# A change to a kernel

A Trainium2 kernel in raw Bass. Each change is traced through the code before it is run; then its result is given, and at the end why.

## The inputs

From the reference program:

~~~python
kernel_name = 'mk_hybrid_d1_jaxref_r8_b0eea7'
~~~

The reference program's inputs, by name, type and shape:

~~~text
L0_attn_a_x: float32 [4, 1024, 128]
L0_attn_a_Wv: float32 [128, 256]
L0_attn_a_bv: float32 [256]
L0_attn_a_Wg: float32 [128, 256]
L0_attn_a_bg: float32 [256]
L0_attn_a_Win: float32 [128, 128]
L0_attn_a_bin_: float32 [128]
L0_attn_a_Wout: float32 [256, 128]
L0_attn_a_bout: float32 [128]
L0_attn_a_g_qq: float32 [128]
L0_attn_a_b_qq: float32 [128]
L0_attn_a_g_qk: float32 [128]
L0_attn_a_b_qk: float32 [128]
L0_attn_a_g_lq: float32 [128]
L0_attn_a_b_lq: float32 [128]
L0_attn_a_g_lk: float32 [128]
L0_attn_a_b_lk: float32 [128]
L0_attn_b_q_w: float32 [16, 64, 128]
L0_attn_b_q_b: float32 [16, 1, 64]
L0_attn_b_k_w: float32 [16, 64, 128]
L0_attn_b_k_b: float32 [16, 1, 64]
L0_attn_b_v_w: float32 [16, 64, 128]
L0_attn_b_v_b: float32 [16, 1, 64]
L0_attn_b_l_w: float32 [128, 1024]
L0_attn_b_l_b: float32 [1, 128]
L0_ffn_Wr: float32 [128, 8]
L0_ffn_W1: float32 [8, 128, 512]
L0_ffn_b1: float32 [8, 512]
L0_ffn_W2: float32 [8, 512, 128]
L0_ffn_b2: float32 [8, 128]
~~~

## The kernel

This version passes the check below. Parts that the changes do not touch are left out, as marked.

~~~python
from contextlib import ExitStack
import concourse.bass as bass
from concourse import mybir
F32 = mybir.dt.float32
F32R = mybir.dt.float32r
BF16 = mybir.dt.bfloat16
U32 = mybir.dt.uint32
I32 = mybir.dt.int32
ALU = mybir.AluOpType
ACT = mybir.ActivationFunctionType
X_AXIS = mybir.AxisListType.X
P = 128
B = 4
S = 1024
T = S // P
HALF = 512
GROUP = 32
INNER = 256
EH = INNER // P
E = 8
CAP = int(S / E * 1.25)
HID = 512
HC = HID // P
SLOTS = E * CAP
ST = SLOTS // P
HEADS = 16
HD = 64
PAIRS = HEADS // 2
EPS = 1e-5
NEWTON = 3
SKIPPED = float(4 * B * SLOTS)
WQ, WQ2, WK, WV = 0, P, 2 * P, 3 * P
def bass_hybrid(nc, x, wv, bv, wg, win, wout, bout, cols_a, wr, w1, b1, w2, b2, wqkv, bqk, bvv, wl, bl, out):
    with ExitStack() as keep:
        def sb(name, shape, dt=F32, stack=keep):
            return stack.enter_context(nc.sbuf_tensor(name, shape, dt))
        def sem(name):
            return keep.enter_context(nc.semaphore(name))
        bank = keep.enter_context(nc.psum_tensor("bank", [P, 8, HALF], F32))
        xres = sb("xres", [P, B * T, P])
        xhat = sb("xhat", [P, T, P])
        xhat_r = sb("xhat_r", [P, T, P])
        xT = sb("xT", [P, S])
        xT_r = sb("xT_r", [P, S])
        ident = sb("ident", [P, P])
        stats = sb("stats", [P, B * T, 6])
        meanvar = sb("meanvar", [P, B * T, 2])
        rstd = sb("rstd", [P, B * T])
        half_var = sb("half_var", [P, B * T])
        varp = sb("varp", [P, B * T])
        newton = sb("newton", [P, B * T])
        shift = sb("shift", [P, B * T])
        magic = sb("magic", [P, B * T], I32)
        warm = sb("warm", [P, 1])
        warmed = sem("warmed")
        w1_sb = sb("w1_sb", [P, E, HID])
        w2_sb = sb("w2_sb", [P, E, HC, P])
        b1_sb = sb("b1_sb", [P, E * HC])
        b2_sb = sb("b2_sb", [P, E])
        wr_sb = sb("wr_sb", [P, E])
        before = sb("before", [P, P], BF16)
        ones = sb("ones", [P, P], BF16)
        rev = sb("rev", [P, E])
        rowbase = sb("rowbase", [P, B, E])
        slot_no = sb("slot_no", [P, CAP])
        bl_sb = sb("bl_sb", [P, P])
        bout_sb = sb("bout_sb", [P, P])
        wl_sb = sb("wl_sb", [P, PAIRS, P])
        bqk_sb = sb("bqk_sb", [P, PAIRS, 3])
        bvv_sb = sb("bvv_sb", [P, PAIRS, P])
        wqkv_sb = sb("wqkv_sb", [P, PAIRS, 4 * P])
        xslots = nc.dram_tensor("xslots", [B * SLOTS, P], F32, kind="Internal").ap()
        owners = nc.dram_tensor("owners", [B * SLOTS, 2], F32, kind="Internal").ap()
        yslots = nc.dram_tensor("yslots", [B * SLOTS, P], F32, kind="Internal").ap()
        load_x0 = [sem("load_x00"), sem("load_x01")]
        load_x = sem("load_x")
        load_a = sem("load_a")
        load_w = sem("load_w")
        load_f = sem("load_f")
        load_r = sem("load_r")
        load_c = sem("load_c")
        a_split = sem("a_split")
        c_bias = sem("c_bias")
        consts = sem("consts")
        magic_set = sem("magic_set")
        pool_step = sem("pool_step")
        dve_step = sem("dve_step")
        zeroed = sem("zeroed")
        la_xhat, la_tr, la_xT, la_hi, la_lo = (sem(n) for n in ("la_xhat", "la_tr", "la_xT", "la_hi", "la_lo"))
# ... lines 90 to 95 stand in the diff
        a_feat, a_vbias, a_u, a_at = sem("a_feat"), sem("a_vbias"), sem("a_u"), sem("a_at")
        a_state, a_gated, a_res = sem("a_state"), sem("a_gated"), sem("a_res")
        f_lg, f_pos, f_str, f_h, f_y, f_ytr = (sem(n) for n in ("f_lg", "f_pos", "f_str", "f_h", "f_y", "f_ytr"))
        f_sub, f_exp, f_m, f_idx = sem("f_sub"), sem("f_exp"), sem("f_m"), sem("f_idx")
        f_kept = sem("f_kept")
        f_plc = sem("f_plc")
        f_xs, f_ha, f_ya, f_ys = (sem(n) for n in ("f_xs", "f_ha", "f_ya", "f_ys"))
        f_sc, f_ld, f_st, f_comb = (sem(n) for n in ("f_sc", "f_ld", "f_st", "f_comb"))
        f_ga = [sem("f_ga0"), sem("f_ga1")]
        f_gq = [sem(f"f_gq{q}") for q in range(4)]
        f_gb = [sem("f_gb0"), sem("f_gb1")]
        c_dup = [sem("c_dup0"), sem("c_dup1")]
        c_first, c_second = ([sem(f"{n}{h}") for h in range(2)] for n in ("c_first", "c_second"))
        c_proj, c_hi, c_pev = (sem(n) for n in ("c_proj", "c_hi", "c_pev"))
        c_low, c_high, c_phalf, g_half = sem("c_low"), sem("c_high"), sem("c_phalf"), sem("g_half")
        c_qk, c_max, c_exp, c_vs, c_av = (sem(n) for n in ("c_qk", "c_max", "c_exp", "c_vs", "c_av"))
        c_ctx = [sem("c_ctx0"), sem("c_ctx1")]
        c_out, c_res = sem("c_out"), sem("c_res")
        m_xhat, m_tr, m_xT = (sem(n) for n in ("m_xhat", "m_tr", "m_xT"))
        g_full, g_free, g_xhat, g_exp, g_chosen, g_idx = (sem(n) for n in ("g_full", "g_free", "g_xhat", "g_exp", "g_chosen", "g_idx"))
        g_sc, g_ld, g_st, g_comb = (sem(n) for n in ("g_sc", "g_ld", "g_st", "g_comb"))
        g_ga = [sem("g_ga0"), sem("g_ga1")]
        g_late = sem("g_late")
        la_warm, la_half = sem("la_warm"), sem("la_half")
        t_hi, t_lo, t_oh = sem("t_hi"), sem("t_lo"), sem("t_oh")
        t_own, t_ld, t_w, t_sum, t_res = (sem(n) for n in ("t_own", "t_ld", "t_w", "t_sum", "t_res"))
        t_rows, t_ahi, t_alo = sem("t_rows"), sem("t_ahi"), sem("t_alo")
        stored = sem("stored")
        waits = sem("waits")
        def hold(engine, s, value):
            engine.wait_ge(s, value)
            engine.sem_inc(waits, 1)
        class Steps:
            def __init__(self, engine, s):
                self.engine, self.sem, self.n = engine, s, 0
            def wait(self):
                self.engine.wait_ge(self.sem, self.n)
            def done(self, ins):
                self.n = self.n + 1
                ins.then_inc(self.sem, 1)
            def then(self, ins):
                self.done(ins)
                self.wait()
        per_row = {
            a_xproj: 2, a_gproj: 4, a_vproj: 4, a_lktr: 2, a_sq: 2, a_sl: 2, a_kv: 4, a_o: 4, a_out: 2,
            a_xs: 2, a_gs: 4, a_v: 4, a_lkt: 2, a_usq: 2, a_feat: 3, a_lq: 1, a_vbias: 4, a_u: 2, a_at: 2, a_state: T - 1,
            a_gated: 4, a_res: 2,
            f_lg: 1, f_pos: 1, f_str: 3, f_h: E, f_y: E, f_ytr: 3, f_sub: 1, f_exp: 1, f_m: 1, f_idx: 1,
            f_xs: 3, f_ha: E, f_ya: E, f_ys: 3, f_ld: 16, f_st: 16, f_comb: 2 * T,
        }
        LN_ROUTE, LN_MAIN, LN_NEXT, LN_BESIDE = 0, 5, 2, 4
        N_ROUTE, N_MAIN = T, [3 * T, 3 * T, 0, 2 * T]
        def shift_vector(v, step, c0, done, n=T):
            c = slice(c0, c0 + n)
            step.wait()
            nc.vector.scalar_tensor_tensor(out=shift[:, c], in0=meanvar[:, c, 0], scalar=-1.0, in1=rstd[:, c],
                                           op0=ALU.mult, op1=ALU.mult).then_inc(done, 1)
        def a_stats_vector(v, step, row):
            stats_vector(v, step, N_MAIN[row], row, range(T))
            aggr_vector(v, step, N_MAIN[row])
        RSTD_PIECES = 3 + 3 * NEWTON
        def rstd_piece(v, step, c0, n, i):
            c = slice(c0, c0 + n)
            y, z = rstd[:, c], newton[:, c]
            step.wait()
            if i == 0:
                step.done(nc.vector.tensor_scalar(varp[:, c], meanvar[:, c, 1], EPS, None, ALU.add))
            elif i == 1:
                step.done(nc.vector.tensor_scalar(half_var[:, c], varp[:, c], -0.5, None, ALU.mult))
                step.done(nc.vector.tensor_scalar(z.bitcast(I32), varp[:, c].bitcast(I32), 1, None, ALU.arith_shift_right))
            elif i == 2:
                step.done(nc.vector.tensor_tensor(y.bitcast(I32), magic[:, c], z.bitcast(I32), ALU.subtract))
            elif i % 3 == 0:
                step.done(nc.vector.tensor_tensor(z, y, y, ALU.mult))
            elif i % 3 == 1:
                step.done(nc.vector.tensor_tensor(z, z, half_var[:, c], ALU.mult))
            else:
                step.done(nc.vector.scalar_tensor_tensor(out=y, in0=z, scalar=1.5, in1=y, op0=ALU.add, op1=ALU.mult))
        def second_rstd_piece(v, step, i):
            if i == RSTD_PIECES:
# ... lines 176 to 224 left out
        def xT_scalar(a, row, bk):
            for h in range(2):
                c = slice(h * HALF, (h + 1) * HALF)
# ... lines 228 to 230 left out
                nc.scalar.activation(xT_hi[:, c], xT[:, c], ACT.Copy).then_inc(la_hi, 1)
        def xT_lo_vector(v, row):
            for h in range(2):
                c = slice(h * HALF, (h + 1) * HALF)
                v.wait_ge(la_hi, 2 * row + h + 1)
                nc.vector.tensor_tensor(xT_lo[:, c], xT[:, c], xT_hi[:, c].bitcast(F32), ALU.subtract).then_inc(la_lo, 1)
# ... lines 237 to 250 left out
        def route_turn_scalar(a, k, bk):
            for h in range(2):
                a.wait_ge(lf_tr, 2 * k + h + 1)
                nc.scalar.activation(xT_r[:, h * HALF:(h + 1) * HALF], bank[:, bk + h, :], ACT.Copy).then_inc(lf_xT, 1)
        def cols(i, n=P):
            return slice(i * n, (i + 1) * n)
# ... lines 257 to 264 left out
        nmax, rsum, rinv, rk = (sb(n, [P, T], stack=stage_f) for n in ("nmax", "rsum", "rinv", "rk"))
# ... lines 266 to 279 left out
        POS_A, POS_F = (5, HALF - T * E), (1, 0)
# ... lines 281 to 323 left out
        def experts_tensor(pe, m, beside, residual=None, turned=TR, begun=False, following=None):
# ... lines 325 to 354 left out
            if following is not None:
# ... lines 356 to 358 left out
            for bk, lo, hi in turned if following is None else TR_AHEAD:
# ... lines 360 to 386 left out
        def first_norm_scalar(a):
            def beside(e):
                if e == E:
                    for h in range(2):
                        c = slice(h * HALF, (h + 1) * HALF)
# ... lines 392 to 448 left out
        def choose_vector(v, step, m):
# ... lines 450 to 456 left out
            for k in range(2):
# ... lines 458 to 460 left out
                step.then(nc.vector.tensor_reduce(rk[:], key[:], X_AXIS, ALU.max))
                step.then(nc.vector.tensor_tensor(oh[:, k], key[:], over_e(rk[:]), ALU.is_equal))
# ... lines 463 to 530 left out
        def scatter_in_attention(p, m, next_row=None):
            r = m + 2
            hold(p, f_idx, m + 1)
            hold(p, a_vproj, 4 * r + 4)
            scatter(p, m, [0])
            hold(p, a_lktr, 2 * r + 2)
            scatter(p, m, [1])
            hold(p, a_sq, 2 * r + 2)
            scatter(p, m, [2])
            for h in range(2):
                hold(p, a_sl, 2 * r + h + 1)
                scatter(p, m, [3 + h])
            for k in range(2):
                hold(p, a_kv, 4 * r + 2 * k + 1)
                scatter(p, m, [5 + k])
            for k in range(4):
                hold(p, a_o, 4 * r + k + 1)
                scatter(p, m, [7 + k])
                if k == 1 and next_row is not None:
                    bias_gpsimd(p, next_row)
            for h in range(2):
                hold(p, a_out, 2 * r + h + 1)
                scatter(p, m, [11 + h])
        def scatter_in_next(p, m):
            r = m + 3
            hold(p, a_xproj, 2 * r + 2)
            scatter(p, m, [13])
            for k in range(2):
                hold(p, a_gproj, 4 * r + 2 * k + 2)
                scatter(p, m, [14 + k])
        def beside_expert(p, i):
            hold(p, f_h, E + i + 1)
        def gather(p, step, m, b):
            hold(p, f_comb, 2 * T * m)
            step.then(nc.gpsimd.tensor_copy(row_g[:].rearrange("p k t -> p (k t)"),
                                            row_ring[:, bass.ds(b, 1), :].rearrange("p a c -> p (a c)")))
            hold(p, f_st, 16 * (m + 1))
            for q in range(4):
                for k in range(2):
                    beside_expert(p, 11 + 2 * q + k)
                    for t in (2 * q, 2 * q + 1):
                        nc.gpsimd.indirect_dma_start(out=yg[:, k, t, :], out_offset=None, in_=yslots[:, :],
                                                     in_offset=bass.IndirectOffsetOnAxis(ap=row_g[:, k, t:t + 1], axis=0),
                                                     bounds_check=B * SLOTS - 1, oob_is_err=False).then_inc(f_gq[q], 16)
        def load_slots(sp, m, b):
            hold(sp, f_st, 16 * m)
            hold(sp, f_sc, 256 * m)
            sp.dma_start(slots_sb[:], xslots[bass.ds(b * SLOTS, SLOTS), :].rearrange("(i p) c -> p i c", p=P)).then_inc(f_ld, 16)
        def store_slots(sp, m, b):
            hold(sp, f_ys, 3 * (m + 1))
            sp.dma_start(yslots[bass.ds(b * SLOTS, SLOTS), :].rearrange("(i p) c -> p i c", p=P), slots_sb[:]).then_inc(f_st, 16)
        stage_a = ExitStack()
        xhat_r1 = sb("xhat_r1", [P, T, P], stack=stage_a)
        xT_hi, xT_lo = (sb(n, [P, S], F32R, stack=stage_a) for n in ("xT_hi", "xT_lo"))
        wa_sb = sb("wa_sb", [P, P + 2 * INNER], stack=stage_a)
        wa_hi, wa_lo = (sb(n, [P, P + 2 * INNER], F32R, stack=stage_a) for n in ("wa_hi", "wa_lo"))
        WG, WVA = P, P + INNER
        wout_sb = sb("wout_sb", [P, EH, P], stack=stage_a)
        bv_sb = sb("bv_sb", [P, INNER], stack=stage_a)
        ca = sb("ca", [P, 11], stack=stage_a)
        m_quad = sb("m_quad", [P, P], stack=stage_a)
        m_lin = sb("m_lin", [P, P], stack=stage_a)
        base = sb("base", [P, S], stack=stage_a)
        qqT, qkT, lqT, lkT = (sb(n, [P, S], stack=stage_a) for n in ("qqT", "qkT", "lqT", "lkT"))
        gateT = sb("gateT", [P, EH, S], stack=stage_a)
        vact = sb("vact", [P, T, INNER], stack=stage_a)
        lk = sb("lk", [P, T, P], stack=stage_a)
        relu_m = sb("relu_m", [P, S], stack=stage_a)
        attnT = sb("attnT", [P, S], stack=stage_a)
        state = sb("state", [P, T, INNER], stack=stage_a)
        V_BANK = [6, 7, 0, 1]
        KV_BANK = [6, 6, 7, 7, 4, 4, 5]
        slots2, slots3 = (buf[:].rearrange("p t c -> p (t c)")[:, 0:SLOTS].rearrange("p (i c) -> p i c", c=P) for buf in (vact, state))
        def a_tensor(pe, row, route=None, places=None, turn=False, slots=None):
            r = row + 1
            for h in range(2):
                pe.wait_ge(la_hi, 2 * row + h + 1)
                x_hi, x_lo, o = xT_hi[:, cols(h, HALF)], xT_lo[:, cols(h, HALF)], bank[:, 1 - h, :]
                nc.tensor.matmul(o, wa_hi[:, 0:P], x_hi, start=True, stop=False)
                nc.tensor.matmul(o, wa_lo[:, 0:P], x_hi, start=False, stop=False)
                pe.wait_ge(la_lo, 2 * row + h + 1)
# ... lines 612 to 622 stand in the diff
                else:
                    pe.wait_ge(a_xs, 2 * r + 2)
                for t in range(4 * half, 4 * half + 4):
                    x_hi, x_lo, o = xT_hi[:, cols(t)], xT_lo[:, cols(t)], bank[:, V_BANK[t // 2], cols(t % 2, INNER)]
                    nc.tensor.matmul(o, x_hi, wa_hi[:, WVA:], start=True, stop=False)
                    nc.tensor.matmul(o, x_hi, wa_lo[:, WVA:], start=False, stop=False)
                    ins = nc.tensor.matmul(o, x_lo, wa_hi[:, WVA:], start=False, stop=True)
                    if t % 2:
                        ins.then_inc(a_vproj, 1)
            gate(1)
            if places is not None:
                positions(pe, places + 1, POS_A)
            values(0)
            if places is not None:
                pe.wait_ge(f_kept, places + 1)
            gate(0)
            values(1)
            pe.wait_ge(a_gs, 4 * r + 4)
            pe.wait_ge(a_feat, 3 * r + 1)
            for t in range(T):
                ins = nc.tensor.transpose(bank[:, 4 + t // 4, cols(t % 4)], lkT[:, cols(t)], ident[:])
                if t % 4 == 3:
                    ins.then_inc(a_lktr, 1)
            pe.wait_ge(a_feat, 3 * r + 3)
            for t in range(T):
                ins = nc.tensor.matmul(bank[:, 2 + t // 4, cols(t % 4)], qkT[:, cols(t)], qqT[:, cols(t)],
                                       start=True, stop=True)
                if t % 4 == 3:
                    ins.then_inc(a_sq, 1)
            pe.wait_ge(a_lq, r + 1)
            pe.wait_ge(a_vbias, 4 * r + 4)
            for t in range(T):
                ins = nc.tensor.matmul(bank[:, t // 4, cols(t % 4)], lkT[:, cols(t)], lqT[:, cols(t)],
                                       start=True, stop=True)
                if t % 4 == 3:
                    ins.then_inc(a_sl, 1)
            pe.wait_ge(a_v, 4 * r + 4)
            pe.wait_ge(a_lkt, 2 * r + 2)
            for t in range(T - 1):
                ins = nc.tensor.matmul(bank[:, KV_BANK[t], cols(t % 2, INNER)], lk[:, t, :], vact[:, t, :],
                                       start=True, stop=True)
                if t % 2 or t == T - 2:
                    ins.then_inc(a_kv, 1)
            pe.wait_ge(a_at, 2 * r + 2)
            for e in range(EH):
                for t in range(T):
                    o = bank[:, (2 if e == 0 else 0) + t // 4, cols(t % 4)]
                    ins = nc.tensor.matmul(o, vact[:, t, cols(e)], attnT[:, cols(t)], start=True, stop=(t == 0))
                    if t > 0:
                        if e == 0:
                            pe.wait_ge(a_state, 7 * r + t)
                        ins = nc.tensor.matmul(o, state[:, t, cols(e)], lqT[:, cols(t)], start=False, stop=True)
                    if t % 4 == 3:
                        ins.then_inc(a_o, 1)
                if e == 0 and route is not None:
                    route_turn_tensor(pe, route, LN_BESIDE)
            if turn:
                pe.wait_ge(a_gated, 4 * r + 2)
                a_turn_tensor(pe, row + 1, LN_NEXT)
            if route is not None:
                pe.wait_ge(load_r, 16)
                logits_tensor(pe, route, 5)
            if slots is not None:
                pe.wait_ge(a_state, 7 * (r + 1))
                pe.wait_ge(a_gated, 4 * r + 2)
                slots_tensor(pe, slots, slots_sb, TR)
            pe.wait_ge(a_gated, 4 * r + 4)
            for t in range(T):
                for e in range(EH):
                    ins = nc.tensor.matmul(bank[:, 6 + t // 4, cols(t % 4)], gateT[:, e, cols(t)], wout_sb[:, e, :],
                                           start=(e == 0), stop=(e == EH - 1))
                if t % 4 == 3:
                    ins.then_inc(a_out, 1)
        def a_scalar(a, row, route=None, turn=False):
            r = row + 1
            for h in range(2):
                a.wait_ge(a_xproj, 2 * r + h + 1)
                nc.scalar.activation(base[:, cols(h, HALF)], bank[:, 1 - h, :], ACT.Silu, bias=ca[:, 2:3]).then_inc(a_xs, 1)
            for n, e in enumerate((1, 0)):
                for h in range(2):
                    a.wait_ge(a_gproj, 4 * r + 2 * n + h + 1)
                    nc.scalar.activation(gateT[:, e, cols(h, HALF)], bank[:, 4 - 2 * e + h, :], ACT.Silu,
# ... lines 705 to 714 left out
            for h in range(2):
                a.wait_ge(a_u, 2 * r + h + 1)
                nc.scalar.activation(relu_m[:, cols(h, HALF)], relu_m[:, cols(h, HALF)], ACT.Square).then_inc(a_usq, 1)
            if route is not None:
# ... lines 719 to 721 left out
            if route is not None:
# ... lines 723 to 725 left out
            if route is not None:
# ... lines 727 to 735 left out
        def a_vector(v, step, row, route=None, places=None):
            r = row + 1
            def beside(i):
                if route is not None:
# ... lines 740 to 747 left out
            if places is not None:
                kept_vector(v, step, places + 1, POS_A)
            if route is not None:
# ... lines 751 to 766 left out
            for h in range(2):
                v.wait_ge(a_sq, 2 * r + h + 1)
                nc.vector.scalar_tensor_tensor(
                    out=relu_m[:, cols(h, HALF)].rearrange("p (t c) -> p t c", c=P),
# ... lines 771 to 774 left out
            for h in range(2):
                v.wait_ge(a_sl, 2 * r + h + 1)
                step.done(nc.vector.tensor_tensor(
                    attnT[:, cols(h, HALF)].rearrange("p (t c) -> p t c", c=P),
# ... lines 779 to 781 left out
            for h in range(2):
                v.wait_ge(a_usq, 2 * r + h + 1)
                nc.vector.tensor_tensor(attnT[:, cols(h, HALF)], relu_m[:, cols(h, HALF)], attnT[:, cols(h, HALF)],
# ... lines 785 to 799 left out
            for e in range(EH):
                if e == 1 and row == 1:
                    a_stats_vector(v, step, 3)
                for h in range(2):
                    v.wait_ge(a_o, 4 * r + 2 * e + h + 1)
                    nc.vector.tensor_tensor(gateT[:, e, cols(h, HALF)], bank[:, (2 if e == 0 else 0) + h, :],
                                            gateT[:, e, cols(h, HALF)], ALU.mult).then_inc(a_gated, 1)
            if row == 0:
                a_stats_vector(v, step, 2)
            if route is not None:
# ... lines 810 to 812 left out
            if route is not None:
# ... lines 814 to 837 left out
        def rows(h):
            return slice(h * HD, (h + 1) * HD)
# ... lines 840 to 858 left out
        def project(pe, pi, k, bk):
# ... lines 860 to 867 left out
            if k < 4:
                c = (WK, WK, WQ, WQ2)[k]
                for h in range(2):
                    ins = nc.tensor.matmul(bank[rows(h), bk, :], wqkv_sb[:, row, c + h * HD:c + (h + 1) * HD], xT_c[:, cols(k % 2, HALF)],
                                           start=True, stop=True)
            else:
                for t in range(4):
                    for h in range(2):
                        ins = nc.tensor.matmul(bank[rows(h), bk, cols(t)], xT_c[:, cols(8 * (k - 4) + 2 * t + h, HD)],
# ... lines 877 to 880 left out
        def pj_bank(g):
            if split(g):
                return bank[:, PJ[0]:PJ[0] + 2, 0:HALF // 2]
            return bank[:, PJ[0], :].rearrange("p (b c) -> p b c", c=HALF // 2)
        def project_piece(g, r, first, t):
# ... lines 886 to 888 left out
            if k < 4:
                c = (WK, WK, WQ, WQ2)[k]
                n = HALF // 2 if split(g) else HALF
                for h in range(2):
                    ins = nc.tensor.matmul(bank[rows(h), PJ[0] + t, 0:n], wqkv_sb[rows(r), row, c + h * HD:c + (h + 1) * HD],
                                           xT_c[rows(r), k % 2 * HALF + t * n:k % 2 * HALF + (t + 1) * n], start=first, stop=not first)
                return ins
            bk, i, n = (PJ[0] + t // 2, t % 2, 2) if split(g) else (PJ[0], t, 4)
            for h in range(2):
                ins = nc.tensor.matmul(bank[rows(h), bk, cols(i)], xT_c[rows(r), cols(8 * (k - 4) + 2 * t + h, HD)],
                                       wqkv_sb[rows(r), row, WV:WV + P], start=first and i == 0, stop=not first and i == n - 1)
            return ins
        def out_piece(g, r, first, t):
            pi, k = g // T - 1, g % T - 6
            bk, i, n = (PJ[0] + t // 2, t % 2, 2) if split(g) else (PJ[0], t, 4)
            for h in range(2):
                ins = nc.tensor.matmul(bank[rows(h), bk, cols(i)], ctxT[pi % 2][rows(r), cols(8 * k + 2 * t + h, HD)],
# ... lines 906 to 911 left out
        def out_tensor(pe, pi, n, bk):
# ... lines 913 to 915 left out
            for t in range(4):
                for h in range(2):
                    ins = nc.tensor.matmul(bank[rows(h), bk, cols(t)], ctxT[pi % 2][:, cols(8 * n + 2 * t + h, HD)], wl_sb[:, pi % PAIRS, :],
# ... lines 919 to 928 left out
        def qk_evac(a, pi, k, src):
# ... lines 930 to 933 left out
            dst = (kst if k < 2 else qst)[par][:, cols(k % 2, HALF)].rearrange("p (b c) -> p b c", c=HALF // 2)
            c, scale = ((2, 1.0), (2, 1.0), (0, HD ** -0.5), (1, HD ** -0.5))[k]
# ... lines 936 to 941 left out
        def score_part(pe, g, h, half):
# ... lines 943 to 956 left out
            for c in range(2):
                ins = nc.tensor.matmul(bank[rows(c), SC[h][n], :], kk[r, cols(2 * j + c, HD)], qst[pi % 2][r, cols(n, HALF)],
# ... lines 959 to 964 left out
        def context_part(pe, g, r, n, first):
            j, s = g % T, g % 2
            for h in range(2):
                ins = nc.tensor.matmul(bank[rows(h), CX[n], :], vsc[s][rows(r), rows(h)], prob[g % 3][h][rows(r), cols(n, HALF)],
# ... lines 969 to 988 left out
        def score_exp(a, g):
# ... lines 990 to 992 left out
            for h in range(2):
                a.wait_ge(c_max, 2 * g + h + 1)
                nc.scalar.activation(prob[g % 3][h][:].rearrange("p (n c) -> p n c", c=HALF), bank[:, SC[h][0]:SC[h][0] + 2, :],
                                     ACT.Exp, bias=nmx[:, 2 * s + h:2 * s + h + 1],
                                     accum_out=zsum[:, 2 * s + h:2 * s + h + 1]).then_inc(c_exp, 1)
        def scale_v(v, step, g):
# ... lines 999 to 1003 left out
            nc.vector.tensor_tensor(vsc[s][:].rearrange("p (h c) -> p h c", c=HD),
                                    vst[pi % 2][:, j, :].rearrange("p (h c) -> p h c", c=HD),
                                    zinv[:, 2 * s:2 * s + 2].unsqueeze(2).to_broadcast([P, 2, HD]), ALU.mult).then_inc(c_vs, 1)
        def ctx_low_vector(v, pi):
# ... lines 1008 to 1010 left out
            nc.vector.tensor_copy(ctxT[pi % 2][:, cols(0, HALF)], bank[:, CX[0], :]).then_inc(c_ctx[0], 1)
        def ctx_high_scalar(a, pi):
# ... lines 1013 to 1015 left out
            nc.scalar.activation(ctxT[pi % 2][:, cols(1, HALF)], bank[:, CX[1], :], ACT.Copy).then_inc(c_ctx[1], 1)
# ... lines 1017 to 1051 left out
        def turned(bk, lo, hi, src, r):
            for t in range(lo, hi):
                for c in range(2):
                    ins = nc.tensor.matmul(bank[rows(c), bk, cols(2 * t + r, HD)], src(t)[rows(r), rows(c)], ident[rows(r), rows(r)],
                                           start=True, stop=True)
            return ins
        def chunk_piece(pe, g, r, first, q):
# ... lines 1059 to 1072 left out
            elif kind == "lg":
                for t in (2 * q, 2 * q + 1):
                    for h in range(2):
                        ins = nc.tensor.matmul(bank[rows(h), bk, t * E:(t + 1) * E], xT_r[rows(r), cols(2 * t + h, HD)], wr_sb[rows(r), :],
                                               start=first and t == 0, stop=not first and t == T - 1)
            elif kind == "pos":
# ... lines 1079 to 1083 left out
                for t in (range(3) if q == 0 else range(3, T - 1)):
                    for c in range(2):
                        ins = nc.tensor.matmul(pos[rows(c), t + 1:T, :], ones[rows(r), rows(c)],
                                               chosen[rows(r), t:t + 1, :].to_broadcast([HD, T - 1 - t, E]),
                                               start=False, stop=not first and t == T - 2)
            elif kind == "up":
                e = i // 2
                for h in range(2):
                    ins = nc.tensor.matmul(bank[rows(h), bk, cols(q, CAP)], w1_sb[rows(r), e, cols(4 * (i % 2) + 2 * q + h, HD)],
# ... lines 1093 to 1099 left out
        def chunk_scalar(a, g):
# ... lines 1101 to 1110 left out
            if kind == "xr":
                nc.scalar.activation(xT_r[:, cols(i, HALF)], src, ACT.Copy).then_inc(g_free, 1)
            elif kind == "ln":
                nc.scalar.activation(xTs[(b + 1) % 2][:, cols(i, HALF)], src, ACT.Copy).then_inc(g_free, 1)
# ... lines 1115 to 1139 left out
        def newton_vector(v, step, c0, rounds, first, n=T):
            c = slice(c0, c0 + n)
# ... lines 1142 to 1195 left out
        def f_route_vector(v, step, b, piece):
# ... lines 1197 to 1199 left out
            def best(k, p_now):
# ... lines 1201 to 1203 left out
                step.then(nc.vector.tensor_reduce(rk[:], key[:], X_AXIS, ALU.max))
                step.then(nc.vector.tensor_tensor(oh[:, k], key[:], over_e(rk[:]), ALU.is_equal))
# ... lines 1206 to 1386 left out
        def c_scalar(a):
            for k in range(4):
                qk_evac(a, 0, k, bank[:, FIRST_PJ[k], :].rearrange("p (b c) -> p b c", c=HALF // 2))
# ... lines 1390 to 1404 left out
        def c_vector(v, step):
            v.wait_ge(load_c, 48)
            bq = bqk_sb[:, :, 0:2]
            nc.vector.tensor_scalar(bq, bq, HD ** -0.5, None, ALU.mult).then_inc(c_bias, 1)
# ... lines 1409 to 1411 left out
            for h in range(2):
                v_evac(v, 0, 4 + h, bank[:, FIRST_PJ[4 + h], :].rearrange("p (b c) -> p b c", c=HALF // 2))
# ... lines 1414 to 1430 left out
            for n in range(2):
                out_vector(v, NPAIRS - 1, n, bank[:, PJ[n], :].rearrange("p (b c) -> p b c", c=HALF // 2))
# ... lines 1433 to 1440 left out
        def store_third(sp, h):
            hold(sp, g_comb, 2 * T * B - 4 * (1 - h))
            r = slice((B - 2) * S + h * HALF, (B - 2) * S + (h + 1) * HALF)
            sp.dma_start(out[r, :].rearrange("(t p) c -> p t c", p=P),
                         xres[:, (B - 2) * T + 4 * h:(B - 2) * T + 4 * h + 4, :]).then_inc(stored, 16)
        def first_swap(sp):
            for half, done in enumerate((c_first, c_second)):
                hold(sp, c_hi, 1 + half)
                for h in range(2):
                    sp.dma_start(kst2[0][rows(1 - h), cols(half, HALF)], kst[0][rows(h), cols(half, HALF)]).then_inc(done[h], 16)
        def c_sync(sp):
            first_swap(sp)
            store_slots(sp, 3, 2)
            for g in range(LAST + 1):
# ... lines 1455 to 1458 left out
                slots = slice(fb * SLOTS, (fb + 1) * SLOTS)
# ... lines 1460 to 1546 left out
        def split_last(p, step):
            hold(p, lf_xhat, 2 * B)
            for h in range(2):
                t = slice(4 * h, 4 * h + 4)
# ... lines 1551 to 1657 left out
        def spread_tensor(pe, m):
            pe.wait_ge(t_lo, 2)
            for t in range(T):
                pe.wait_ge(t_oh, t + 1)
                for bk, lo, hi in SPREAD:
                    for part in (xh_hi, xh_lo):
                        ins = nc.tensor.matmul(bank[:, bk, 0:(hi - lo) * P], part[:, t, :],
                                               oh_t[t][:, lo * P:hi * P],
                                               start=(t == 0 and part is xh_hi), stop=(t == T - 1 and part is xh_lo))
# ... lines 1667 to 1687 left out
        def _(sp):
# ... lines 1689 to 1722 left out
            for h in range(2):
# ... lines 1724 to 1726 left out
                r = slice((B - 1) * S + h * HALF, (B - 1) * S + (h + 1) * HALF)
# ... lines 1728 to 1732 left out
        def _(p):
# ... lines 1734 to 1751 left out
            for g in range(P // GROUP):
                r = slice(g * GROUP, (g + 1) * GROUP)
# ... lines 1754 to 1763 left out
            nc.gpsimd.tensor_tensor(wa_lo[:], wa_sb[:], wa_hi[:].bitcast(F32), ALU.subtract).then_inc(a_split, 1)
# ... lines 1765 to 1792 left out
        def _(a):
# ... lines 1794 to 1796 left out
            nc.scalar.activation(wa_hi[:], wa_sb[:], ACT.Copy).then_inc(a_split, 1)
# ... lines 1798 to 1872 left out
def kernel(**inputs):
# ... lines 1874 to 1882 left out
    def pairs(c, swap):
        w, b = get(f"attn_b_{c}_w").reshape(PAIRS, 2, HD, P), get(f"attn_b_{c}_b").reshape(PAIRS, 2, HD)
        w, b = (w[:, ::-1], b[:, ::-1]) if swap else (w, b)
        return w.reshape(PAIRS, P, P).transpose(2, 0, 1), b.reshape(PAIRS, P).T
    parts = [pairs(c, swap) for c, swap in (("q", False), ("q", True), ("k", False), ("v", False))]
# ... lines 1888 to 1903 left out
~~~

## The check

Each version is built for the chip and then run in the instruction-level simulator with its race detector on. The run must end, and the outputs must be finite and agree with the reference within bounds. A version can fail by a data race, a semaphore race, a deadlock, NaN or inf, wrong values, a read of memory that it has not written, or a refusal by the build. The simulator fills memory that was never written with NaN and refuses most reads of bytes that still belong to an earlier tile.

## Change 1, to the kernel above

~~~diff
--- before.py
+++ after.py
@@ -90,6 +90,7 @@
         lf_xhat, lf_tr, lf_xT = (sem(n) for n in ("lf_xhat", "lf_tr", "lf_xT"))
         la_rstd, lf_rstd = sem("la_rstd"), sem("lf_rstd")
         a_bias, a_lq = sem("a_bias"), sem("a_lq")
+        a_ghalf = sem("a_ghalf")
         a_xproj, a_gproj, a_vproj, a_lktr = sem("a_xproj"), sem("a_gproj"), sem("a_vproj"), sem("a_lktr")
         a_sq, a_sl, a_kv, a_o, a_out = sem("a_sq"), sem("a_sl"), sem("a_kv"), sem("a_o"), sem("a_out")
         a_xs, a_gs, a_v, a_lkt, a_usq = sem("a_xs"), sem("a_gs"), sem("a_v"), sem("a_lkt"), sem("a_usq")
@@ -612,11 +613,19 @@
                 nc.tensor.matmul(o, wa_hi[:, 0:P], x_lo, start=False, stop=True).then_inc(a_xproj, 1)
             def gate(e):
                 c = slice(WG + e * P, WG + (e + 1) * P)
-                for h in range(2):
-                    x_hi, x_lo, o = xT_hi[:, cols(h, HALF)], xT_lo[:, cols(h, HALF)], bank[:, 4 - 2 * e + h, :]
-                    nc.tensor.matmul(o, wa_hi[:, c], x_hi, start=True, stop=False)
-                    nc.tensor.matmul(o, wa_lo[:, c], x_hi, start=False, stop=False)
-                    nc.tensor.matmul(o, wa_hi[:, c], x_lo, start=False, stop=True).then_inc(a_gproj, 1)
+                for swap in range(2):
+                    if swap:
+                        pe.wait_ge(a_ghalf, 2 * row + 2 - e)
+                    for w, x in ((wa_hi, xT_hi), (wa_lo, xT_hi), (wa_hi, xT_lo)):
+                        for h in range(2):
+                            k = (h + swap) % 2
+                            rk = slice(k * HD, (k + 1) * HD)
+                            ins = nc.tensor.matmul(bank[:, 4 - 2 * e + h, :], w[rk, c], x[rk, cols(h, HALF)],
+                                                   start=(swap == 0 and x is xT_hi and w is wa_hi), stop=(swap == 1 and x is xT_lo))
+                            if swap and x is xT_lo:
+                                ins.then_inc(a_gproj, 1)
+                    if swap == 0:
+                        ins.then_inc(a_ghalf, 1)
             def values(half):
                 if half == 0:
                     pe.wait_ge(a_res, 2 * r)
~~~

### Trace

1. The diff, hunk by hunk.
 - Hunk 1 adds one semaphore, `a_ghalf`.
 - Hunk 2 rewrites `gate(e)`. Each K=128 product becomes two K=64 products on partitions 0:64 and 64:128 of `wa_hi`, `wa_lo`, `xT_hi`, `xT_lo`. The outputs stay in banks `4 - 2 * e + h`. A wait and an increment on `a_ghalf` are added, and the increments of `a_gproj` move to the end of the second pass.

2. Semaphore supply. The printed names, with lists expanded, come to 131 including `a_ghalf`, against 256 in hardware. How many of them are reserved is not visible, but one more is a small step. There is room.

3. Names inside `gate`. `w`, `x`, `k`, `rk`, `ins` are assigned in the nested function and so are local to it. The outer parameter `x` and the SBUF tile `rk` are unchanged elsewhere. `HD` is 64 and `cols` is defined above. `values` sets its own `x_hi`, `x_lo`, `o`, so it needs nothing that gate used to hold.

4. Trips of `gate(1)`, with `c` = 256:384 (WG = 128) and banks 2, 3.
 - swap 0, hi·hi: h=0 takes k=0, rows 0:64, into bank 2, start; h=1 takes k=1, rows 64:128, into bank 3, start.
 - swap 0, lo·hi and hi·lo: the same tiles, start False. For `wa_lo, xT_hi` the test `w is wa_hi` is false; for `wa_hi, xT_lo` the test `x is xT_hi` is false.
 - swap 1: h=0 takes k=1 into bank 2, h=1 takes k=0 into bank 3, no start, and stop on the `xT_lo` products.
 Bank 2 receives hi·hi, lo·hi, hi·lo over rows 0:64 and again over 64:128. That is the old sum of three K=128 products. Bank 3 gets the same terms with the halves reversed. `gate(0)` does this in banks 4 and 5. Only the order of fp32 additions changes.

5. Could a start clear a partial sum of its neighbour? `first_mm` clears the bits of one 2 KiB bank over the quadrants written. The two open groups lie in different banks, and each bank sees exactly one start, its first matmul. All 128 partitions and all 512 columns are written each time, so every later product finds its bits set. Nothing is lost.

6. Could two row tiles write one bank at the same time? The Trainium skill's PSUM page says that two TensorE writes from different row tiles of one tiling mode into one bank × quadrant raise a collision.
 In swap 0 bank 2 belongs to row tile 0 and bank 3 to row tile 64, so simultaneous writes hit different banks. In swap 1 the tiles change banks. Between them stands `pe.wait_ge(a_ghalf, 2 * row + 2 - e)`.
 The increment is on `ins`, the last swap-0 matmul: h=1, row tile 64, bank 3. The hazard for swap 1's first matmul (row tile 64, bank 2) is with row tile 0's last write of bank 2, the matmul just before. The Trainium skill's TensorE page says matmuls complete in program order even across concurrent tiles and that one increment on the last is sound. The increment therefore covers both tiles, and it is attached to the engine instruction rather than a nop.

7. The values of `a_ghalf`. Row 0: `gate(1)` increments to 1 and waits for 0+2-1 = 1; `gate(0)` increments to 2 and waits for 2. Row 1: 3 and 3, then 4 and 4. Row 3: 7 and 7, 8 and 8.
 Is an offset of one row needed, as in the `a_` waits with `r = row + 1`? Those semaphores stand in `per_row`; row 0 waits `a_res` for 2 and `a_xproj` for 3, so they evidently start one row ahead by an initial increment that is left out. `a_ghalf` is absent from `per_row` and its wait uses `row`, like `la_hi`, so starting from 0 fits. Were the wait met early, there would be a hazard; with a count from 0 each target equals exactly the increments issued so far. The increment is issued before the wait, and the matmul needs nothing later, so no hang. Only PE raises and waits on it.

8. `a_gproj` counts. Increments occur only for `swap and x is xT_lo`, once per h, so 2 per gate and 4 per row, as `per_row` states. `a_scalar` waits `4 * r + 2 * n + h + 1` with e = (1, 0)[n] and reads `bank[:, 4 - 2 * e + h, :]`. The first increment follows bank 2's final product, the second bank 3's. While ScalarE reads bank 2, PE may still write bank 3: a different bank. The scatter hold `4 * r + 2 * k + 2` still gets its counts.

9. Input readiness. The x loop waits `la_hi` and `la_lo` for both h before gate starts, so all of `xT_hi` and `xT_lo`, every partition, is written. `wa_hi` and `wa_lo` were already read by that loop for columns 0:P, and one instruction each writes the whole tile. Release of `xT_hi` for the next row comes with or after `values(1)`, still later on PE; the exact wait is left out.

10. Neighbours of gate on PE. Before `gate(1)` come full-height products into banks 1 and 0. After it, `positions` goes to bank 5 and `values(0)` to banks 6, 7. Before `gate(0)`, with places, `f_kept` closes the use of bank 5. `values(1)` writes banks 0, 1 after `a_xs`. Transposes into banks 4, 5 follow `a_gs >= 4r+4`, which requires all gate matmuls complete. Banks 2, 3 come later still. No partial-row product meets another row tile in its bank. Lines left out between rows are untouched, and the first write of each gate bank sits where it was.

11. Is a K=64 F32R operand legal? Slices start at partitions 0 and 64, both allowed tile rows; stationary and moving share `rk`; 128 output columns from partition 0 fit the full column group that float32r forces; N = 512 is one bank of fp32. Half-height products already appear in `project_piece` and `turned`, though the visible weights there are F32. The Trainium skill does not say that float32r excludes row tiles. This stays the main residual doubt, along with the detector's view of tile completion order.

12. Weighing: no fault is found. The riskiest new access is swap 1's write of bank `4 - 2 * e` from row tile 64 after row tile 0's writes, closed by `pe.wait_ge(a_ghalf, 2 * row + 2 - e)` together with in-order matmul completion. The forecast is a pass.

Verdict before the run: it passes the check (chance of passing: 84 in 100).

### Result

The version passed the check. It also gave the right result on a Trainium2 chip.

## Why change 1 passed

A near version failed with a data race:

~~~text
PsumBankConflict: PSUM bank conflict (core 0): Activation READ(bank) and the earlier PE WRITE(bank) both use PSUM bank 2, partitions 0-31, and nothing orders them: the earlier instruction is PE instruction #26 and engine Activation is only synchronized with PE instructions through #25.
Prior Instruction I-8589 :  PE Matmult out=[dt.float32@bank_set+1024:[[4096, 128], [1, 512]]] in=[dt.float32r@xT_lo_set+65536:[[1024, 64], [1, 512]], dt.float32r@wa_hi_set+41216:[[640, 64], [1, 128]]] start_tensor_calc=False stop_tensor_calc=True tile_size=(64, 128) tile_position=(64, 0)  update:S[a_gproj]++1
[cut]
~~~

From that version to this one:

~~~diff
--- before.py
+++ after.py
@@ -618,6 +618,7 @@
                         pe.wait_ge(a_ghalf, 2 * row + 2 - e)
                     for w, x in ((wa_hi, xT_hi), (wa_lo, xT_hi), (wa_hi, xT_lo)):
-                        for k in range(2):
-                            h, rk = (k + swap) % 2, slice(k * HD, (k + 1) * HD)
+                        for h in range(2):
+                            k = (h + swap) % 2
+                            rk = slice(k * HD, (k + 1) * HD)
                             ins = nc.tensor.matmul(bank[:, 4 - 2 * e + h, :], w[rk, c], x[rk, cols(h, HALF)],
                                                    start=(swap == 0 and x is xT_hi and w is wa_hi), stop=(swap == 1 and x is xT_lo))
~~~

The easiest place to break is the match between the order in which banks finish and the order in which ScalarE reads them. `a_scalar` waits for `4 * r + 2 * n + h + 1`, then reads `bank[:, 4 - 2 * e + h, :]`. The first `a_gproj` increment of a gate must therefore mean bank `4 - 2 * e` is complete. `for h in range(2):` with `k = (h + swap) % 2` keeps this: in swap 1, bank 2 receives its last product before bank 3.

The near version looped over `k` and set `h = (k + swap) % 2`. In swap 1, `k` = 0 gave `h` = 1, so bank 3 took the first increment. The first wait then admitted ScalarE to bank 2 before the last product there. The message names that matmul: offset 1024 is 2 × 512, bank 2, `tile_position=(64, 0)`, hence `k` = 1. Activation was synchronized only through #25, and the write was #26.

The second risk is row tiles exchanging banks between passes. The Trainium skill's PSUM page states that different row tiles of one tiling mode writing one bank and quadrant at the same time collide. `pe.wait_ge(a_ghalf, 2 * row + 2 - e)` waits on the last swap-0 matmul. By the skill's TensorE page, matmuls complete in program order, so that one increment covers both tiles.

The trace in hindsight. The forecast was right. Step 8 decided the point on which the near version failed: "The first increment follows bank 2's final product, the second bank 3's". Step 6 closed the row-tile exchange. 

Step 7 rested on a guess for the left-out start values ("evidently start one row ahead"), and step 9 left the release of `xT_hi` to an unseen wait. The pass fits both but does not show those lines.

Step 11's doubt about K=64 float32r row tiles is settled: the near version's message shows such a matmul built with `tile_size=(64, 128)`, and this version gave the right result on the chip. Step 11's doubt about the detector's view of tile completion is settled by the check. No run without the `a_ghalf` wait is shown.

To carry over. When a matmul is split into row tiles that exchange PSUM banks, check that each counted increment still follows the last write of the bank its reader takes at that count. Check also that a completion wait or an explicit drain separates the two row tiles' writes to one bank.
